# A change to a kernel

A Trainium2 kernel in raw Bass. Each change is traced through the code before it is run; then its result is given, and at the end why.

## The inputs

From the reference program:

~~~python
kernel_name = 'mk_seq_postln_d2_jaxref_r8_b38f14'
~~~

The reference program's inputs, by name, type and shape:

~~~text
L0_attn_x: float32 [1, 2048, 128]
L0_attn_w_qkv: float32 [3072, 128]
L0_attn_w_out: float32 [128, 1024]
L0_ffn_W1: float32 [128, 512]
L0_ffn_b1: float32 [512]
L0_ffn_W2: float32 [512, 128]
L0_ffn_b2: float32 [128]
L1_attn_dn_g: float32 [128]
L1_attn_dn_b: float32 [128]
L1_attn_gates_w: float32 [128, 384]
L1_attn_gates_b: float32 [384]
L1_attn_lr_w: float32 [128, 1]
L1_attn_lr_b: float32 [1]
L1_attn_out_w: float32 [128, 128]
L1_attn_out_b: float32 [128]
L1_attn_mn_g: float32 [128]
L1_attn_mn_b: float32 [128]
L1_attn_w1: float32 [128, 128]
L1_attn_b1: float32 [128]
L1_attn_w2: float32 [128, 128]
L1_attn_b2: float32 [128]
L1_ffn_routing_token: float32 [128]
L1_ffn_gamma_l: float32 [128]
L1_ffn_w1_l: float32 [64, 128]
L1_ffn_b1_l: float32 [64]
L1_ffn_w2_l: float32 [128, 64]
L1_ffn_b2_l: float32 [128]
L1_ffn_gamma_h: float32 [128]
L1_ffn_w1_h: float32 [512, 128]
L1_ffn_b1_h: float32 [512]
L1_ffn_w2_h: float32 [128, 512]
L1_ffn_b2_h: float32 [128]
~~~

## The kernel

This version passes the check below. Parts that the changes do not touch are left out, as marked.

~~~python
from contextlib import ExitStack
import numpy as np
import concourse.bass as bass
from concourse import mybir
F32 = mybir.dt.float32
F32R = mybir.dt.float32r
BF16 = mybir.dt.bfloat16
I32 = mybir.dt.int32
ALU = mybir.AluOpType
ACT = mybir.ActivationFunctionType
AX_X = mybir.AxisListType.X
P = 128
# ... lines 13 to 15 left out
def wait(eng, sem, value):
    if static(value) and value <= 0:
        return
    eng.wait_ge(sem, value)
# ... lines 20 to 26 left out
def window_masks(blocked):
# ... lines 28 to 31 left out
    return out.transpose(1, 0, 2).copy()
def square_masks(levels):
# ... lines 34 to 37 left out
    return np.stack(out).astype(np.float32).transpose(1, 0, 2).copy()
def build(nc, x, w_q, w_k, w_v, w_o, late_weights, row_vectors, kv_bias, out, late):
    T, C = x.shape
    INNER = w_v.shape[1]
    D = 64
    H = INNER // D
    NB = T // P
    G = 2
# ... lines 46 to 57 left out
    TG = T // 512
    GB = NB // TG
# ... lines 60 to 63 left out
    KVW = 2 * C + 1
# ... lines 65 to 68 left out
    NLEV = 5
    NH = NB // 2
# ... lines 71 to 84 left out
    assert 2 << NLEV == SQ and GB * TG == NB
# ... lines 86 to 97 left out
    squares_dram = nc.inline_tensor(square_masks(NLEV), name="square_masks").ap()
# ... lines 99 to 101 left out
    with ExitStack() as ctx:
        scope = [ctx]
        def sb(name, shape, dt=F32):
            return scope[0].enter_context(nc.sbuf_tensor(name, shape, dt))
        def bank(name):
            return ctx.enter_context(nc.psum_tensor(name, [P, 512], F32))
        def sem(name):
            return ctx.enter_context(nc.semaphore(name))
# ... lines 110 to 118 left out
        square_mask = sb("square_mask", [P, NLEV + 3, SQ])
        before = sb("before", [P, P])
# ... lines 121 to 137 left out
        xn = sb("xn", [P, NB, C])
        xnT = sb("xnT", [P, T])
        wv_high = sb("wv_high", [P, INNER], F32R)
        wv_low = sb("wv_low", [P, INNER], F32R)
        xv_high = sb("xv_high", [P, NB, P + D], F32R)
        xv_low = sb("xv_low", [P, NB, P + D], F32R)
        stat = sb("stat", [P, NB])
        mean2 = sb("mean2", [P, NB])
        rms = sb("rms", [P, NB])
        t_cos = sb("t_cos", [P, G, GH, P])
        t_sin = sb("t_sin", [P, G, GH, P])
        t_swap = sb("t_swap", [P, G, GH, P])
        qk = sb("qk", [P, G, GH, WINDOW + P])
        zeros = sb("zeros", [P, PAIRS, WINDOW])
        negative_max = sb("negative_max", [P, G, 2, PAIRS])
        inv_total = sb("inv_total", [P, G, 2, PAIRS])
        probs = sb("probs", [P, G, PAIRS, 2, KEYS])
        probsT = sb("probsT", [P, G, PAIRS, P])
        v_own = sb("v_own", [P, V_SLOTS, 2, H // 2, DV])
        v_before = sb("v_before", [P, 2, 2, H // 2, DV])
        o_sb = sb("o_sb", [P, G, PAIRS, 2, D])
        oT = sb("oT", [P, NCH, P])
        first.close()
        scope[0] = ctx
        XA = sb("XA", [P, NB, C])
        XB = sb("XB", [P, NB, C])
        xT = sb("xT", [P, T])
        XC = sb("XC", [P, NB, C])
        XD = sb("XD", [P, NB, C])
        XE = sb("XE", [P, NB, C])
        inverse_k = sb("inverse_k", [P, P])
        ones = sb("ones", [P, P])
        ones_bf = sb("ones_bf", [P, P], BF16)
        second = ExitStack()
        scope[0] = second
        kv = sb("kv", [P, NB, KVW + 3])
        keys_T = sb("keys_T", [P, NB, C])
        gram = sb("gram", [P, NB, SQ])
        gram_across = sb("gram_across", [P, NB, SQ])
        quarters_T = sb("quarters_T", [P, NLEV, NB, SQ])
        squares_inv = sb("squares_inv", [P, NB, SQ])
# ... lines 179 to 187 stand in the diff
        e_matrix = sb("e_matrix", [P, C])
        delta_bias = sb("delta_bias", [P, C])
        weighted_keys = keys_T
        second.close()
        scope[0] = ctx
        hid = sb("hid", [P, max(NF, NHF), T])
        light = sb("light", [P, T])
        token_scores = sb("token_scores", [P, NB])
        exp_scores = sb("exp_scores", [P, 2, NB])
        args = sb("args", [P, NB])
        log_in = sb("log_in", [P, 1])
        one = sb("one", [P, 1])
        a_unit = sb("a_unit", [P, 1])
        a_rebased = sb("a_rebased", [P, 1])
        escore = sb("escore", [P, NB])
        unread_minima = sb("unread_minima", [P, NB])
        unread_tests = sb("unread_tests", [P, DIGITS + 1, NB])
        partials = sb("partials", [P, 2])
        counts = sb("counts", [P, DIGITS], BF16)
        digit_widths = sb("digit_widths", [P, ROUNDS, DIGITS])
        tried = sb("tried", [P, DIGITS])
        ends = sb("ends", [P, 2])
        ends_max = sb("ends_max", [2, 1])
        ends_diagonal = sb("ends_diagonal", [2, 2])
        base = sb("base", [P, 1])
        log_a = sb("log_a", [P, 1])
        theta = sb("theta", [P, 1])
        low = sb("low", [P, 1])
        digit = sb("digit", [P, 1])
        need = sb("need", [P, 1])
        key = sb("key", [P, NB])
        strict = sb("strict", [P, NB])
        tie = sb("tie", [P, NB])
        tied = sb("tied", [P, NB])
        factor = sb("factor", [P, NB])
        tie_totals = sb("tie_totals", [NB, P])
        sel = sb("sel", [P, NB])
        score = sb("score", [P, NB])
        upper, lower = slice(0, SQ), slice(SQ, P)
        halves = (upper, lower)
        S_banks = ctx.enter_context(nc.psum_tensor("S", [P, 2, 512], F32))
        S = S_banks[:, :, 0:PAIRS * KEYS].rearrange("p e (m k) -> p e m k", m=PAIRS)
# ... lines 230 to 234 left out
        B = [S_banks[:, 0], S_banks[:, 1], QK[0][:], QK[1][:], PT[:], VY[:], O_banks[:, 0], O_banks[:, 1]]
# ... lines 236 to 257 left out
        xv_staged = sem("xv_staged")
        qk_zeroed = sem("qk_zeroed")
        v_ones = sem("v_ones")
        xv_split = sem("xv_split")
        wv_split = sem("wv_split")
        v_ps = sem("v_ps")
        v_kept = sem("v_kept")
        v_moved = [sem(f"v_moved{s}") for s in range(2)]
        o_ps = sem("o_ps")
        o_kept = sem("o_kept")
        oT_ps = sem("oT_ps")
        oT_done = sem("oT_done")
        y_ps = sem("y_ps")
        r1_done = sem("r1_done")
        inverse_totals_done = sem("inverse_totals_done")
        k_tail_kept = sem("k_tail_kept")
        wq_scaled = sem("wq_scaled")
        ld_late = sem("ld_late")
        roots_wanted = sem("roots_wanted")
        roots_done = sem("roots_done")
        second_roots_done = sem("second_roots_done")
        x1_ready = sem("x1_ready")
        x1_biased = sem("x1_biased")
        tokens_ready = sem("tokens_ready")
        channels_ps = sem("channels_ps")
        channels_kept = sem("channels_kept")
        hidden_ps = sem("hidden_ps")
        hidden_kept = sem("hidden_kept")
        ffn_ps = sem("ffn_ps")
        ffn_added = sem("ffn_added")
        kv_ps = sem("kv_ps")
        kv_done = sem("kv_done")
        keys_normalised = sem("keys_normalised")
        gram_ps = sem("gram_ps")
        gram_done = sem("gram_done")
        pairs_inverted = sem("pairs_inverted")
        quarters_masked = sem("quarters_masked")
        bx_ps = sem("bx_ps")
        bx_kept = sem("bx_kept")
        updates_ps = sem("updates_ps")
        inverses_updated = sem("inverses_updated")
        transposes_updated = sem("transposes_updated")
# ... lines 300 to 307 stand in the diff
        g_kept = sem("g_kept")
        z_ps = sem("z_ps")
        z_kept = sem("z_kept")
        e_ps = sem("e_ps")
        e_kept = sem("e_kept")
        delta_bias_ps = sem("delta_bias_ps")
        delta_bias_kept = sem("delta_bias_kept")
        delta_ps = sem("delta_ps")
        delta_added = sem("delta_added")
        mlp_base_done = sem("mlp_base_done")
        mlp_hidden_ps = sem("mlp_hidden_ps")
        mlp_hidden_kept = sem("mlp_hidden_kept")
        mlp_ps = sem("mlp_ps")
        mlp_added = sem("mlp_added")
        x3_ready = sem("x3_ready")
        light_base_done = sem("light_base_done")
        routing_scores_done = sem("routing_scores_done")
        light_hidden_ps = sem("light_hidden_ps")
        light_hidden_kept = sem("light_hidden_kept")
        heavy_hidden_ps = sem("heavy_hidden_ps")
        heavy_hidden_kept = sem("heavy_hidden_kept")
        light_ps = sem("light_ps")
        light_added = sem("light_added")
        heavy_ps = sem("heavy_ps")
        heavy_kept = sem("heavy_kept")
        ends_reduced = sem("ends_reduced")
        endsT_ps = sem("endsT_ps")
        ends_diagonal_done = sem("ends_diagonal_done")
        ends_ps = sem("ends_ps")
        partials_ready = sem("partials_ready")
        a_ps = sem("a_ps")
        counts_ready = sem("counts_ready")
        counts_ps = sem("counts_ps")
        arguments_ready = sem("arguments_ready")
        exponentials_ready = sem("exponentials_ready")
        log_wanted = sem("log_wanted")
        log_done = sem("log_done")
        key_done = sem("key_done")
        strict_done = sem("strict_done")
        strict_ps = sem("strict_ps")
        tie_done = sem("tie_done")
        ties_ps = sem("ties_ps")
# ... lines 350 to 370 left out
        def _(sp):
# ... lines 372 to 381 left out
            def move_v(b):
                sp.wait_ge(qk_zeroed, 3)
                sp.wait_ge(v_kept, G * b + G)
                wait(sp, o_ps, G * b - G)
# ... lines 386 to 438 left out
        def _(pe):
            half = lambda u: u % G
            block_of = lambda u: slice(u // G * P, u // G * P + P)
            def project_qk(u):
                for j, w in enumerate((wq, wk)):
                    wait(pe, rope_products_done, 2 * (u - 1) + j + 1)
# ... lines 445 to 448 left out
            def project_v(u):
                b = u // G
                pe.wait_ge(xv_split, u // UG + 1)
                wait(pe, r1_done, u - 4)
                wait(pe, v_kept, u)
                for e in range(2):
                    tok = slice(D * e, D * e + P)
                    f = slice((half(u) * 2 + e) * GH * D // 2, (half(u) * 2 + e + 1) * GH * D // 2)
                    to = VY[:, e * GH * D // 2:(e + 1) * GH * D // 2]
                    nc.tensor.matmul(to, xv_high[:, b, tok], wv_high[:, f], start=True, stop=False)
                    nc.tensor.matmul(to, xv_high[:, b, tok], wv_low[:, f], start=False, stop=False)
                    last = nc.tensor.matmul(to, xv_low[:, b, tok], wv_high[:, f], start=False, stop=True)
                last.then_inc(v_ps, 1)
            def scores(u):
                pe.wait_ge(rope_done, 2 * u + 2)
                wait(pe, max_done, 2 * u)
# ... lines 465 to 472 left out
            def transpose_probs(u):
                pe.wait_ge(exp_done, 2 * u + 2)
                wait(pe, oT_done, u - 1)
# ... lines 476 to 479 left out
            def attend(u):
# ... lines 481 to 483 left out
                wait(pe, o_kept, u)
# ... lines 485 to 500 left out
            def project_out(u):
# ... lines 502 to 505 left out
                wait(pe, r1_done, u)
# ... lines 507 to 546 left out
            tok = lambda n: slice(n * P, (n + 1) * P)
            grp = lambda q: slice(q * 512, (q + 1) * 512)
            def to_channels(stage, q, src, arrived, count):
                t = stage * TG + q
                pe.wait_ge(arrived, count)
                wait(pe, channels_kept, t - 1)
                for i in range(GB):
                    last = nc.tensor.transpose(B[t % 2][:, tok(i)], src(GB * q + i), ident[:])
                last.then_inc(channels_ps, 1)
            pe.wait_ge(ld_late, LATE_LOADS)
            def hidden1(q):
                pe.wait_ge(channels_kept, q + 1)
                for j in range(NF):
                    n = NF * q + j
                    wait(pe, hidden_kept, n - 3)
                    nc.tensor.matmul(B[2 + j], W["w_f1"][:, tok(j)], xT[:, grp(q)], start=True,
                                     stop=True).then_inc(hidden_ps, 1)
            def out1(q):
                pe.wait_ge(hidden_kept, NF * (q + 1))
                wait(pe, ffn_added, q - 1)
                for i in range(GB):
                    for j in range(NF):
                        last = nc.tensor.matmul(B[6 + q % 2][:, tok(i)], hid[:, j, tok(GB * q + i)],
                                                W["w_f2"][:, tok(j)], start=(j == 0), stop=(j == NF - 1))
# ... lines 571 to 580 left out
            def keys_and_values(q):
                pe.wait_ge(channels_kept, TG + q + 1)
                for n in range(GB * q, GB * q + GB):
                    wait(pe, kv_done, n - 3)
                    nc.tensor.matmul(B[2 + n % 4][:, 0:KVW], xT[:, tok(n)], W["w_kv"], start=True,
                                     stop=True).then_inc(kv_ps, 1)
            def key_products(q):
                pe.wait_ge(channels_kept, 2 * TG + q + 1)
                wait(pe, gram_done, q - 1)
                for i in range(GB):
                    n = GB * q + i
                    last = nc.tensor.matmul(B[6 + q % 2][:, tok(i)], keys_T[:, n, :], keys_T[:, n, :], start=True, stop=True)
# ... lines 593 to 598 left out
            for s in range(TG + 1):
                if s < TG:
                    to_channels(2, s, lambda n: kv[:, n, 0:C], keys_normalised, s + 1)
                if s >= 1:
                    key_products(s - 1)
            in_bank = lambda n: slice(SQ * (n % NH), SQ * (n % NH) + SQ)
            half_of = lambda i: range(NH * i, NH * i + NH)
            def first_products(l, i):
                pe.wait_ge(quarters_masked, 2 * l + i + 1)
                if l == 0:
                    pe.wait_ge(pairs_inverted, 2 * i + 1)
                wait(pe, inverses_updated, 2 * l + i - 1)
                wait(pe, bx_kept, 2 * l + i - 1)
                for n in half_of(i):
                    for h in halves:
                        last = nc.tensor.matmul(B[4 + i][h, in_bank(n)], quarters_T[h, l, n, :], squares_inv[h, n, :],
                                                start=True, stop=True)
                last.then_inc(bx_ps, 1)
            def second_products(l, i):
                pe.wait_ge(bx_kept, 2 * l + i + 1)
                if l == 0:
                    pe.wait_ge(pairs_inverted, 2 * i + 2)
                    pe.wait_ge(gram_done, TG)
                wait(pe, transposes_updated, 2 * l + i - 1)
                for n in half_of(i):
                    for h in halves if l < NLEV - 1 else halves[:1]:
                        last = nc.tensor.matmul(B[2 + i][h, in_bank(n)], squares_invT[h, n, :], bx[h, n, :], start=True, stop=True)
                last.then_inc(updates_ps, 1)
                for n in half_of(i):
                    for h in halves:
                        last = nc.tensor.matmul(B[6 + i][h, in_bank(n)], bx[h, n, :], squares_invT[h, n, :], start=True, stop=True)
                last.then_inc(updates_ps, 1)
            for l in range(NLEV):
                for i in range(2):
                    first_products(l, i)
                for i in range(2):
                    second_products(l, i)
            for i in range(2):
                pe.wait_ge(inverses_updated, 2 * NLEV - 1 + i)
                for n in half_of(i):
                    last = nc.tensor.matmul(B[4 + i][lower, in_bank(n)], gram_across[upper, n, :], squares_inv[upper, n, :],
                                            start=True, stop=True)
                last.then_inc(bx_ps, 1)
            for i in range(2):
                pe.wait_ge(bx_kept, 2 * NLEV + i + 1)
                pe.wait_ge(transposes_updated, 2 * NLEV - 1 + i)
                for n in half_of(i):
# ... lines 646 to 689 stand in the diff
            nc.tensor.matmul(B[3][:, 0:C], zT[:, 0:C], W["w_do"], start=True, stop=True).then_inc(e_ps, 1)
            pe.wait_ge(z_kept, 2)
            nc.tensor.matmul(B[4][:, 0:C], z_bias[:], W["w_do"], start=True, stop=True).then_inc(delta_bias_ps, 1)
            pe.wait_ge(e_kept, 1)
            for q in range(TG):
                if q == TG - 1:
                    pe.wait_ge(delta_bias_kept, 1)
                for i in range(GB):
                    last = nc.tensor.matmul(B[DELTA_BANKS[q]][:, tok(i)], xT[:, tok(GB * q + i)], e_matrix[:], start=True, stop=True)
                last.then_inc(delta_ps, 1)
            for s in range(TG + 2):
                if s < TG:
                    to_channels(3, s, lambda n: XB[:, n, :], mn_tokens_ready, s + 1)
                if 1 <= s <= TG:
                    q = s - 1
                    pe.wait_ge(channels_kept, 3 * TG + q + 1)
                    wait(pe, mlp_hidden_kept, q - 1)
                    nc.tensor.matmul(B[2 + q % 2], W["w_m1"], xT[:, grp(q)], start=True, stop=True).then_inc(mlp_hidden_ps, 1)
                if s >= 2:
                    q = s - 2
                    pe.wait_ge(mlp_hidden_kept, q + 1)
                    pe.wait_ge(delta_added, min(q + 1, 2))
                    wait(pe, mlp_added, q - 1)
                    for i in range(GB):
                        last = nc.tensor.matmul(B[6 + q % 2][:, tok(i)], hid[:, 0, tok(GB * q + i)], W["w_m2"],
                                                start=True, stop=True)
                    last.then_inc(mlp_ps, 1)
            def ffn_piece(p):
                side, q = PIECES[p // PIECES_EACH]
                part = p % PIECES_EACH
                half = part % 2
                if side == "in" and part < 2:
                    if half == 0:
                        pe.wait_ge(gains_folded, 2)
                        pe.wait_ge(channels_kept, 4 * TG + q + 1)
                        wait(pe, light_hidden_kept, q)
                    c = slice(q * 512 + 256 * half, q * 512 + 256 * half + 256)
                    last = nc.tensor.matmul(B[5][0:LF, 256 * half:256 * half + 256], W["w_l1"], xT[:, c],
                                            start=True, stop=True)
                    if half == 1:
                        last.then_inc(light_hidden_ps, 1)
                elif side == "in":
                    j = part // 2 - 1
                    n = NHF * q + j
                    if half == 0:
                        wait(pe, heavy_hidden_kept, n - 1)
                    c = slice(q * 512 + 256 * half, q * 512 + 256 * half + 256)
                    last = nc.tensor.matmul(B[3 + n % 2][:, 256 * half:256 * half + 256], W["w_h1"][:, tok(j)],
# ... lines 738 to 740 left out
                elif part < 2:
                    if half == 0:
                        pe.wait_ge(channels_kept, 5 * TG)
                        pe.wait_ge(light_hidden_kept, q + 1)
                        wait(pe, light_added, q)
                    for i in range(2 * half, 2 * half + 2):
                        last = nc.tensor.matmul(B[0][:, tok(i)], light[0:LF, tok(GB * q + i)], W["w_l2"][0:LF],
# ... lines 748 to 750 left out
                else:
                    i = part // 2 - 1
                    if part == 2:
                        pe.wait_ge(heavy_hidden_kept, NHF * (q + 1))
                        wait(pe, heavy_kept, q)
                    for j in range(NHF // 2 * half, NHF // 2 * (half + 1)):
                        last = nc.tensor.matmul(B[2][:, tok(i)], hid[:, j, tok(GB * q + i)], W["w_h2"][:, tok(j)],
# ... lines 758 to 811 left out
        def _(dve):
# ... lines 813 to 817 left out
            def rope_products(u):
                tok = slice(u // G * P, u // G * P + P)
                for j in range(2):
                    dve.wait_ge(qk_ps, 2 * u + j + 1)
                    wait(dve, rope_done, 2 * (u - 1))
                    for dst, table in ((t_cos, cos), (t_sin, sin)):
                        last = nc.vector.tensor_tensor(dst[:, u % G, PAIRS * j:PAIRS * j + PAIRS], QK[j][:].rearrange("p (m t) -> p m t", m=PAIRS),
                                                       table[:, tok].unsqueeze(1).broadcast_to([P, PAIRS, P]), ALU.mult)
                    last.then_inc(rope_products_done, 1)
            def mask_scores(u):
                dve.wait_ge(scores_done, u + 1)
                wait(dve, probsT_ps, u - 1)
                for e in range(2):
                    for m in range(PAIRS):
                        last = nc.vector.tensor_tensor_reduce(out=probs[:, u % G, m, e, :], in0=S[:, e, m, :],
                                                              in1=masks[:, min(u // G, 1), :], scale=-1.0, scalar=3e38, op0=ALU.add,
                                                              op1=ALU.min, accum_out=negative_max[:, u % G, e, m:m + 1])
                    last.then_inc(max_done, 1)
            def normalise(u):
                dve.wait_ge(o_ps, u + 1)
                wait(dve, oT_ps, u - 1)
# ... lines 839 to 850 left out
            def residual(u):
                b = u // G
                dve.wait_ge(y_ps, u + 1)
                wait(dve, r1_done, u)
                onto = x_sb if u % G == 0 else r1
                nc.vector.tensor_tensor(r1[:, b, :], onto[:, b, :], VY[:, 0:C], ALU.add).then_inc(r1_done, 1)
            roots = [0]
            mv_count = [0]
            def norm_request(src, q, meanwhile=lambda: None):
# ... lines 860 to 869 left out
                nc.vector.tensor_scalar(var_eps[:, GB * q:GB * q + GB], mean_var[:, GB * q:GB * q + GB, 1], EPS, None,
                                        ALU.add).then_inc(roots_wanted, 1)
# ... lines 872 to 885 left out
            bank4 = lambda b: B[b].rearrange("p (n c) -> p n c", n=GB)
            spread = lambda v: v.unsqueeze(1).broadcast_to([P, GB, C])
            dve.wait_ge(ld_x[0], 16)
            for n in range(GB):
                last = nc.vector.tensor_tensor_reduce(out=xn[:, n, :], in0=x_sb[:, n, :], in1=x_sb[:, n, :],
                                                      scale=1.0, scalar=0.0, op0=ALU.mult, op1=ALU.add,
# ... lines 892 to 924 left out
            for q in range(TG):
                dve.wait_ge(ffn_ps, q + 1)
                dve.wait_ge(x1_biased, q + 1)
                nc.vector.tensor_tensor(XC[:, grp(q)], bank4(6 + q % 2), XB[:, grp(q)], ALU.add).then_inc(ffn_added, 1)
# ... lines 929 to 933 left out
            def normalised_keys(q):
                dve.wait_ge(roots_done, roots[0] - TG + q + 1)
                nc.vector.tensor_tensor(kv[:, grp(q), 0:C], kv[:, grp(q), 0:C],
                                        rstd[:, grp(q)].unsqueeze(2).broadcast_to([P, GB, C]), ALU.mult).then_inc(keys_normalised, 1)
            roots[0] += TG
            for q in range(TG):
                for n in range(GB * q, GB * q + GB):
                    dve.wait_ge(kv_ps, n + 1)
                    nc.vector.tensor_tensor(kv[:, n, 0:KVW], B[2 + n % 4][:, 0:KVW], kv_bias_rows[:], ALU.add).then_inc(kv_done, 1)
# ... lines 943 to 945 left out
            normalised_keys(TG - 1)
            half_of = lambda i: slice(NH * i, NH * i + NH)
            bank8 = lambda b: B[b].rearrange("p (n k) -> p n k", n=NH)
            masked = lambda m: square_mask[:, m:m + 1, :].broadcast_to([P, NH, SQ])
            def mask_quarters(l, i):
                n = half_of(i)
                nc.vector.tensor_tensor(quarters_T[:, l, n], gram[:, n], masked(l), ALU.mult).then_inc(quarters_masked, 1)
            def invert_pairs(i):
                n = half_of(i)
                dve.wait_ge(gram_done, (i + 1) * TG // 2)
                nc.vector.tensor_tensor(squares_inv[:, n], gram[:, n], masked(NLEV + 1), ALU.mult).then_inc(dve_step, 1)
                nc.vector.tensor_tensor(squares_invT[:, n], gram[:, n], masked(NLEV), ALU.mult).then_inc(dve_step, 1)
                mask_quarters(0, i)
                count[0] += 2
                dve.wait_ge(dve_step, count[0])
                for t in (squares_inv, squares_invT):
                    nc.vector.tensor_tensor(t[:, n], t[:, n], masked(NLEV + 2), ALU.add).then_inc(pairs_inverted, 1)
            for i in range(2):
                invert_pairs(i)
            for l in range(NLEV):
                if l + 1 < NLEV:
                    for i in range(2):
                        mask_quarters(l + 1, i)
                if l < TG:
                    nc.vector.tensor_tensor(weighted_keys[:, grp(l)], kv[:, grp(l), 0:C],
                                            kv[:, grp(l), 2 * C:2 * C + 1].broadcast_to([P, GB, C]), ALU.mult).then_inc(weighted_keys_done, 1)
                if l == NLEV - 1:
                    dve.wait_ge(zeroed, 1)
                for i in range(2):
                    n = half_of(i)
                    dve.wait_ge(updates_ps, 4 * l + 2 * i + 1)
                    h = slice(0, P) if l < NLEV - 1 else upper
                    nc.vector.tensor_tensor(squares_inv[h, n], squares_inv[h, n], bank8(2 + i)[h], ALU.subtract).then_inc(inverses_updated, 1)
                    dve.wait_ge(updates_ps, 4 * l + 2 * i + 2)
                    if l < NLEV - 1:
                        last = nc.vector.tensor_tensor(squares_invT[:, n], squares_invT[:, n], bank8(6 + i), ALU.subtract)
                    else:
                        for h in halves:
                            last = nc.vector.tensor_tensor(invT[h, n, h], squares_invT[h, n], bank8(6 + i)[h], ALU.subtract)
                    last.then_inc(transposes_updated, 1)
            for i in range(2):
# ... lines 987 to 1000 stand in the diff
            nc.vector.tensor_tensor(delta_bias[:], B[4][:, 0:C], row["b_do"], ALU.add).then_inc(delta_bias_kept, 1)
            for q in range(TG):
                dve.wait_ge(delta_ps, q + 1)
                dve.wait_ge(delta_bias_added, q + 1)
                nc.vector.tensor_tensor(XD[:, grp(q)], bank4(DELTA_BANKS[q]), XC[:, grp(q)], ALU.add).then_inc(delta_added, 1)
                dve.wait_ge(delta_added, q + 1)
                norm_request(XD, q)
                if q >= 1:
                    standardise(XB, XD, q - 1, mn_tokens_ready)
            standardise(XB, XD, TG - 1, mn_tokens_ready)
            def routing_scores(q):
                dve.wait_ge(x3_ready, q + 1)
                for n in range(GB * q, GB * q + GB):
                    last = nc.vector.tensor_tensor_reduce(out=XC[:, n, :], in0=XA[:, n, :], in1=row["token"], scale=1.0,
                                                          scalar=0.0, op0=ALU.mult, op1=ALU.add, accum_out=token_scores[:, n:n + 1])
                last.then_inc(routing_scores_done, 1)
            for q in range(TG):
                dve.wait_ge(mlp_ps, q + 1)
                dve.wait_ge(mlp_base_done, q + 1)
                nc.vector.tensor_tensor(XE[:, grp(q)], bank4(6 + q % 2), XC[:, grp(q)], ALU.add).then_inc(mlp_added, 1)
                dve.wait_ge(mlp_added, q + 1)
                norm_request(XE, q, lambda: routing_scores(q - 2) if q >= 2 else None)
                if q >= 1:
                    standardise(XA, XE, q - 1, x3_ready)
            standardise(XA, XE, TG - 1, x3_ready)
            routing_scores(TG - 2)
            routing_scores(TG - 1)
            dve.wait_ge(routing_scores_done, TG)
            nc.vector.tensor_reduce(ends[:, 0:1], token_scores[:], AX_X, ALU.max).then_inc(ends_reduced, 1)
            nc.vector.tensor_reduce(ends[:, 1:2], token_scores[:], AX_X, ALU.max, apply_absolute_value=True).then_inc(ends_reduced, 1)
            def take_ffn(p):
                side, q = PIECES[p // PIECES_EACH]
                if side == "out" and p % PIECES_EACH == 1:
                    dve.wait_ge(light_ps, q + 1)
                    dve.wait_ge(light_base_done, q + 1)
                    nc.vector.tensor_tensor(XC[:, grp(q)], bank4(0), XC[:, grp(q)], ALU.add).then_inc(light_added, 1)
                if side == "out" and p % PIECES_EACH == PIECES_EACH - 1:
                    dve.wait_ge(heavy_ps, q + 1)
                    nc.vector.tensor_tensor(XE[:, grp(q)], bank4(2), spread(row["b_h2"]), ALU.add).then_inc(heavy_kept, 1)
            dve.wait_ge(endsT_ps, 1)
            chained(nc.vector.tensor_reduce(ends_max[:], B[6][0:2, 0:P], AX_X, ALU.max))
# ... lines 1042 to 1056 left out
            def try_values(r):
                if r == 0:
                    last = nc.vector.tensor_scalar(tried[:], digit_widths[:, r], low[:], None, ALU.add)
                else:
                    found_digit(r - 1)
                    last = nc.vector.tensor_scalar(tried[:], digit_widths[:, r], digit[:], low[:], ALU.add, ALU.add)
                last.then_inc(tried_done, 1)
            def count_reached(r):
                dve.wait_ge(tried_done, r + 1)
                for k in range(DIGITS):
                    last = nc.vector.tensor_scalar(unread_tests[:, k], token_scores[:], tried[:, k:k + 1], None, ALU.is_ge, ALU.add,
# ... lines 1068 to 1070 left out
            for i in range(DESCENT - 1):
# ... lines 1072 to 1083 left out
                nc.vector.tensor_scalar(unread_minima[:], exp_scores[:, used % 2], a_now, None, ALU.min, ALU.add,
                                        accum_out=partials[:, 0:1]).then_inc(partials_ready, 1)
                if i - 3 in REBASE:
                    dve.wait_ge(log_done, REBASE.index(i - 3) + 1)
                    chained(nc.vector.tensor_tensor(base[:], base[:], log_a[:], ALU.add))
# ... lines 1089 to 1091 left out
                else:
                    dve.wait_ge(tried_done, i // 2 + 1)
                    if i > 1:
                        count[0] += 1
                        nc.vector.tensor_tensor(low[:], low[:], digit[:], ALU.add).then_inc(dve_step, 1)
# ... lines 1097 to 1104 left out
            nc.vector.tensor_tensor(low[:], low[:], digit[:], ALU.add).then_inc(dve_step, 1)
            count_reached(ROUNDS - 1)
            found_digit(ROUNDS - 1)
            chained(nc.vector.tensor_tensor(low[:], low[:], digit[:], ALU.add))
            dve.wait_ge(log_done, len(REBASE) + 1)
            chained(nc.vector.tensor_tensor(theta[:], base[:], log_a[:], ALU.add))
# ... lines 1111 to 1114 left out
            nc.vector.tensor_scalar(strict[:], key[:], low[:], None, ALU.is_gt, ALU.add,
# ... lines 1116 to 1118 left out
            chained(nc.vector.tensor_scalar(factor[:], escore[:], -1.0, 1.0, ALU.mult, ALU.add))
            chained(nc.vector.tensor_tensor(factor[:], factor[:], escore[:], ALU.add))
            dve.wait_ge(strict_ps, 1)
            nc.vector.tensor_scalar(need[:], B[6][:, 0:1], -1.0, float(HEAVY), ALU.mult, ALU.add).then_inc(small_done, 1)
# ... lines 1123 to 1130 left out
            nc.vector.tensor_tensor(sel[:], sel[:], strict[:], ALU.add).then_inc(selection_done, 1)
            for q in range(TG):
                dve.wait_ge(weighted, q + 1)
                nc.vector.tensor_tensor(XE[:, grp(q)], XE[:, grp(q)], XC[:, grp(q)], ALU.add).then_inc(combined, 1)
# ... lines 1135 to 1142 left out
        def _(act):
# ... lines 1144 to 1149 left out
            def keep_probsT(u):
                act.wait_ge(probsT_ps, u + 1)
                wait(act, o_ps, u - 1)
                nc.scalar.copy(probsT[:, u % G], PT[:].rearrange("p (m q) -> p m q", m=PAIRS)).then_inc(probsT_done, 1)
            def keep_v(u):
# ... lines 1155 to 1159 left out
                nc.scalar.copy(v_own[:, b % V_SLOTS, :, PAIRS * h:PAIRS * h + PAIRS, 0:D],
                               VY[:].rearrange("p (e m d) -> p e m d", e=2, m=PAIRS)).then_inc(v_kept, 1)
            def keep_oT(u):
                act.wait_ge(oT_ps, u + 1)
                wait(act, y_ps, u - 1)
                nc.scalar.copy(oT[:, PAIRS * (u % G):PAIRS * (u % G) + PAIRS, :],
                               PT[:].rearrange("p (n q) -> p n q", n=PAIRS)).then_inc(oT_done, 1)
            def stage_x(q):
                own = xnT[:, 512 * q:512 * q + 512].rearrange("p (n t) -> p n t", n=GB)
                nc.scalar.copy(xv_high[:, GB * q:GB * q + GB, 0:P], own)
                nc.scalar.copy(xv_high[:, GB * q:GB * q + GB, P:P + D], own[:, :, 0:D]).then_inc(xv_staged, 1)
            def keep_xnT(q):
                act.wait_ge(xT_ps, q + 1)
                nc.scalar.copy(xnT[:, 512 * q:512 * q + 512], PT[:]).then_inc(xT_kept, 1)
# ... lines 1174 to 1177 left out
            for h in range(G):
                act.wait_ge(ld_qk[h], 32)
                nc.scalar.mul(half(wq, h), half(wq, h), SCALE).then_inc(wq_scaled, 1)
# ... lines 1181 to 1184 left out
            for h in range(G):
                w = slice(h * GH * D, (h + 1) * GH * D)
                last = nc.scalar.copy(wv_high[:, w].rearrange("p (e m d) -> p e m d", e=2, m=PAIRS),
# ... lines 1188 to 1216 left out
            bank4 = lambda b: B[b].rearrange("p (n c) -> p n c", n=GB)
            def from_transposes(stage, q, dst, scale=None, bias=None):
                t = stage * TG + q
                act.wait_ge(channels_ps, t + 1)
                if scale is None:
                    nc.scalar.copy(dst[:, grp(q)], B[t % 2]).then_inc(channels_kept, 1)
                else:
                    nc.scalar.activation(dst[:, grp(q)], B[t % 2], ACT.Identity, bias=bias, scale=scale).then_inc(channels_kept, 1)
            act.wait_ge(ld_late, LATE_LOADS)
            nc.scalar.mul(W["w_l1"], W["w_l1"], W["gam_l"]).then_inc(gains_folded, 1)
            nc.scalar.mul(W["w_h1"], W["w_h1"], W["gam_h"]).then_inc(gains_folded, 1)
            for q in range(TG + 1):
                if q < TG:
                    from_transposes(0, q, xT)
                if q >= 1:
                    for j in range(NF):
                        act.wait_ge(hidden_ps, NF * (q - 1) + j + 1)
                        nc.scalar.activation(hid[:, j, grp(q - 1)], B[2 + j], ACT.Relu,
                                             bias=W["b_f1"][:, j:j + 1]).then_inc(hidden_kept, 1)
            def scaled(q, stage, arrived):
                act.wait_ge(arrived, q + 1)
                act.wait_ge(second_roots_done, stage * TG + q + 1)
                for n in range(GB * q, GB * q + GB):
                    last = nc.scalar.mul(XB[:, n, :], XA[:, n, :], rstd2[:, n:n + 1])
                last.then_inc(tokens_ready, 1)
            def key_squares(q):
                for n in range(GB * q, GB * q + GB):
                    act.wait_ge(kv_done, n + 1)
                    last = nc.scalar.activation(XD[:, n, :], kv[:, n, 0:C], ACT.Square, accum_out=var_eps[:, n:n + 1])
                last.then_inc(roots_wanted, 1)
            for s in range(TG + 2):
                if s < TG:
                    scaled(s, 0, x2_ready)
                if 1 <= s <= TG:
                    from_transposes(1, s - 1, xT, W["dn_g"], W["dn_b"])
                if s >= 2:
                    key_squares(s - 2)
            khT_flat = keys_T[:].rearrange("p n c -> p (n c)")
            for s in range(TG + 1):
                if s < TG:
                    from_transposes(2, s, khT_flat)
                if s >= 1:
                    act.wait_ge(gram_ps, s)
                    n, products = slice(GB * s - GB, GB * s), bank4(6 + (s - 1) % 2)
                    for h in halves:
                        nc.scalar.copy(gram[h, n], products[h, :, h])
                    nc.scalar.copy(gram_across[upper, n], products[upper, :, lower]).then_inc(gram_done, 1)
            for l in range(NLEV + 1):
                for i in range(2):
# ... lines 1266 to 1277 stand in the diff
            nc.scalar.copy(z_bias[:], zT[:, C:C + 1].broadcast_to([P, C])).then_inc(z_kept, 1)
            act.wait_ge(e_ps, 1)
            nc.scalar.copy(e_matrix[:], B[3][:, 0:C]).then_inc(e_kept, 1)
            for s in range(TG + 1):
                if s < TG:
                    from_transposes(3, s, xT, W["mn_g"], W["mn_b"])
                if s >= 1:
                    act.wait_ge(mlp_hidden_ps, s)
                    nc.scalar.activation(hid[:, 0, grp(s - 1)], B[2 + (s - 1) % 2], ACT.Relu,
                                         bias=W["m_b1"]).then_inc(mlp_hidden_kept, 1)
            def activate(p):
                side, q = PIECES[p // PIECES_EACH]
                part = p % PIECES_EACH
                if side == "in" and part == 1:
                    act.wait_ge(light_hidden_ps, q + 1)
                    nc.scalar.activation(light[0:LF, grp(q)], B[5][0:LF, :], ACT.Gelu, bias=W["b_l1"][0:LF]).then_inc(light_hidden_kept, 1)
                elif side == "in" and part % 2 == 1:
                    j = part // 2 - 1
                    n = NHF * q + j
                    act.wait_ge(heavy_hidden_ps, n + 1)
                    nc.scalar.activation(hid[:, j, grp(q)], B[3 + n % 2], ACT.Gelu,
                                         bias=W["b_h1"][:, j:j + 1]).then_inc(heavy_hidden_kept, 1)
            def exponentials_of_scores(m):
                act.wait_ge(arguments_ready, m + 1)
                nc.scalar.activation(exp_scores[:, m % 2], args[:], ACT.Exp).then_inc(exponentials_ready, 1)
            def activate_pieces(ps):
                for p in ps:
                    activate(p)
            for q in range(2):
                scaled(q, 1, x3_ready)
                from_transposes(4, q, xT)
            scaled(2, 1, x3_ready)
            activate_pieces(range(0, 4))
            from_transposes(4, 2, xT)
            activate_pieces(range(4, 6))
            scaled(3, 1, x3_ready)
            exponentials_of_scores(0)
            activate_pieces(range(6, PIECES_EACH))
            from_transposes(4, 3, xT)
            activate_pieces(range(PIECES_EACH, BEFORE_DESCENT))
            for i in range(DESCENT):
# ... lines 1319 to 1328 left out
            for q in range(TG):
                act.wait_ge(heavy_kept, q + 1)
                for n in range(GB * q, GB * q + GB):
                    last = nc.scalar.mul(XE[:, n, :], XE[:, n, :], sel[:, n:n + 1])
                last.then_inc(weighted, 1)
            for q in range(TG):
# ... lines 1335 to 1340 left out
                for n in range(GB * q + VECTOR_SHARE, GB * q + GB):
                    last = nc.scalar.mul(XA[:, n, :], XA[:, n, :], rstd[:, n:n + 1])
                last.then_inc(share_done, 1)
        @block.gpsimd
        def _(pool):
            def rope_sum(u):
                h = u % G
                if u >= G:
                    pool.wait_ge(scores_done, u - G + 1)
                    pool.wait_ge(rope_done, 2 * (u - G) + 2)
                    nc.gpsimd.tensor_tensor(qk[:, h, PAIRS:, 0:WINDOW], qk[:, h, PAIRS:, P:P + WINDOW], zeros[:],
                                            ALU.add).then_inc(k_tail_kept, 1)
                pool.wait_ge(rope_products_done, 2 * u + 2)
                pool.wait_ge(swapped[h], 64 * (u // G + 1) + (64 if h == 0 else 0))
                wait(pool, k_tail_kept, u - G + 1)
                for j in range(2):
                    c = slice(PAIRS * j, PAIRS * j + PAIRS)
                    nc.gpsimd.tensor_tensor(qk[:, h, c, WINDOW:WINDOW + P], t_cos[:, h, c], t_swap[:, h, c],
                                            ALU.add).then_inc(rope_done, 1)
# ... lines 1360 to 1365 left out
            def inverse_rms(k, n0, n1):
                pool.wait_ge(squares_done, k)
                nc.gpsimd.tensor_scalar(mean2[:, n0:n1], stat[:, n0:n1], 1.0 / C, 1e-6, ALU.mult,
                                        ALU.add).then_inc(mean_squares_done, 1)
# ... lines 1370 to 1406 left out
            for q in range(TG):
                pool.wait_ge(x1_ready, q + 1)
                nc.gpsimd.tensor_tensor(XB[:, grp(q)], XA[:, grp(q)], spread(row["b_f2"]), ALU.add).then_inc(x1_biased, 1)
            nc.gpsimd.memset(invT[:], 0.0).then_inc(zeroed, 1)
# ... lines 1411 to 1413 left out
            for q in range(TG):
                inverse_root(q)
                second_root(q, ALU.add, EPS)
            for q in range(TG):
                inverse_root(q)
            pool.wait_ge(weighted_keys_done, TG)
            for q in range(TG):
                nc.gpsimd.tensor_tensor(XE[:, grp(q)], XA[:, grp(q)], spread(row["b_m2"]), ALU.add).then_inc(mlp_bias_added, 1)
            pool.wait_ge(mlp_bias_added, TG)
            pool.wait_ge(delta_bias_kept, 1)
            for q in range(TG):
                nc.gpsimd.tensor_tensor(XC[:, grp(q)], XA[:, grp(q)], spread(delta_bias[:]), ALU.add).then_inc(delta_bias_added, 1)
            def mlp_base(q):
                pool.wait_ge(delta_added, q + 1)
                nc.gpsimd.tensor_tensor(XC[:, grp(q)], XD[:, grp(q)], XE[:, grp(q)], ALU.add).then_inc(mlp_base_done, 1)
# ... lines 1429 to 1441 left out
            for q in range(TG):
                nc.gpsimd.tensor_tensor(XC[:, grp(q)], XA[:, grp(q)], spread(row["b_l2"]), ALU.add).then_inc(light_base_done, 1)
# ... lines 1444 to 1496 left out
~~~

## The check

Each version is built for the chip and then run in the instruction-level simulator with its race detector on. The run must end, and the outputs must be finite and agree with the reference within bounds. A version can fail by a data race, a semaphore race, a deadlock, NaN or inf, wrong values, a read of memory that it has not written, or a refusal by the build. The simulator fills memory that was never written with NaN and refuses most reads of bytes that still belong to an earlier tile.

## Change 1, to the kernel above

~~~diff
--- before.py
+++ after.py
@@ -179,9 +179,9 @@
         squares_invT = sb("squares_invT", [P, NB, SQ])
         bx = sb("bx", [P, NB, SQ])
         invT = sb("invT", [P, NB, P])
-        transitions = sb("transitions", [P, NB, 2 * C])
         state = sb("state", [P, NB, C])
-        corrections = sb("corrections", [P, NB, 2 * C])
+        updates = sb("updates", [P, NB, C])
+        minus_corrections_T = sb("minus_corrections_T", [P, NB, P])
         g_matrix = sb("g_matrix", [P, C])
         zT = sb("zT", [P, C + 1])
         z_bias = sb("z_bias", [P, C])
@@ -300,8 +300,8 @@
         corrections_ps = sem("corrections_ps")
         corrections_kept = sem("corrections_kept")
         weighted_keys_done = sem("weighted_keys_done")
-        transitions_ps = sem("transitions_ps")
-        transitions_kept = sem("transitions_kept")
+        chunk_ps = sem("chunk_ps")
+        chunk_kept = sem("chunk_kept")
         state_ps = sem("state_ps")
         state_kept = sem("state_kept")
         g_ps = sem("g_ps")
@@ -646,44 +646,44 @@
                     last = nc.tensor.matmul(B[2 + i][upper, in_bank(n)], bx[lower, n, :], invT[lower, n, lower],
                                             start=True, stop=True)
                 last.then_inc(updates_ps, 1)
-            for m in range(NB // 2):
-                wait(pe, corrections_kept, m - 1)
-                pe.wait_ge(inverses_updated, 2 * NLEV + m // (NH // 2) + 1)
-                for i in range(2):
-                    n = 2 * m + i
-                    last = nc.tensor.matmul(B[m % 2][:, 256 * i:256 * i + 256], invT[:, n, :], kv[:, n, 0:2 * C],
-                                            start=True, stop=True)
+            def correct_keys(q):
+                pe.wait_ge(inverses_updated, 2 * NLEV + q // 2 + 1)
+                wait(pe, corrections_kept, q - 1)
+                for i in range(GB):
+                    n = GB * q + i
+                    last = nc.tensor.matmul(B[q % 2][:, tok(i)], kv[:, n, 0:C], invT[:, n, :], start=True, stop=True)
                 last.then_inc(corrections_ps, 1)
-            for m in range(NB // 2):
-                pe.wait_ge(corrections_kept, m + 1)
-                pe.wait_ge(weighted_keys_done, m // 2 + 1)
-                wait(pe, transitions_kept, m - 1)
-                for i in range(2):
-                    n = 2 * m + i
-                    nc.tensor.matmul(B[2 + m % 2][:, 256 * i:256 * i + C], corrections[:, n, 0:C], kv[:, n, 0:C],
-                                     start=True, stop=True)
-                    last = nc.tensor.matmul(B[2 + m % 2][:, 256 * i + C:256 * i + 256], corrections[:, n, 0:C], weighted_keys[:, n, :],
-                                            start=True, stop=True)
-                last.then_inc(transitions_ps, 1)
+            def correct_values(n):
+                wait(pe, chunk_kept, n - 1)
+                pe.wait_ge(inverses_updated, 2 * NLEV + n // NH + 1)
+                last = nc.tensor.matmul(B[6 - 2 * (n % 2)][:, 0:C], invT[:, n, :], kv[:, n, C:2 * C], start=True, stop=(n == 0),
+                                        skip_group_check=True)
+                if n == 0:
+                    last.then_inc(chunk_ps, 1)
+            def weighted_sum(n):
+                nc.tensor.matmul(B[7][:, 0:C], weighted_keys[:, n, :], updates[:, n, :], start=(n == 0), stop=False,
+                                 skip_group_check=True)
+            correct_values(0)
+            correct_keys(0)
+            correct_values(1)
+            pe.wait_ge(weighted_keys_done, TG)
             for n in range(NB):
-                last = nc.tensor.matmul(B[7][:, 0:C], weighted_keys[:, n, :], corrections[:, n, C:], start=(n == 0), stop=False,
-                                        skip_group_check=True)
+                if n > 0:
+                    pe.wait_ge(corrections_kept, n // GB + 1)
+                    pe.wait_ge(state_kept, n)
+                    nc.tensor.matmul(B[6 - 2 * (n % 2)][:, 0:C], minus_corrections_T[:, n, :], state[:, n, :], start=False, stop=True,
+                                     skip_group_check=True).then_inc(chunk_ps, 1)
+                    weighted_sum(n - 1)
+                    if n % GB == 1 and n // GB + 1 < TG:
+                        correct_keys(n // GB + 1)
+                pe.wait_ge(chunk_kept, n + 1)
                 if n < NB - 1:
-                    wait(pe, state_kept, n - 1)
-                    last = nc.tensor.matmul(B[5 + n % 2][:, 0:C], kv[:, n, 0:C], corrections[:, n, C:], start=True, stop=(n == 0),
-                                            skip_group_check=True)
-                if n > 0:
-                    pe.wait_ge(transitions_kept, n // 2 + 1)
-                    pe.wait_ge(state_kept, n)
-                if 0 < n < NB - 1:
-                    last = nc.tensor.matmul(B[5 + n % 2][:, 0:C], transitions[:, n, 0:C], state[:, n, :], start=False, stop=True,
-                                            skip_group_check=True)
-                if n < NB - 1:
-                    last.then_inc(state_ps, 1)
-                if n > 0:
-                    last = nc.tensor.matmul(B[7][:, 0:C], transitions[:, n, C:], state[:, n, :], start=False, stop=(n == NB - 1),
-                                            skip_group_check=True)
-            last.then_inc(g_ps, 1)
+                    nc.tensor.matmul(B[5][:, 0:C], kv[:, n, 0:C], updates[:, n, :], start=(n == 0), stop=True,
+                                     skip_group_check=True).then_inc(state_ps, 1)
+                if 1 < n + 1 < NB:
+                    correct_values(n + 1)
+            nc.tensor.matmul(B[7][:, 0:C], weighted_keys[:, NB - 1, :], updates[:, NB - 1, :], start=False, stop=True,
+                             skip_group_check=True).then_inc(g_ps, 1)
             pe.wait_ge(g_kept, 1)
             nc.tensor.matmul(B[2][:, 0:C + 1], g_matrix[:], W["w_qT"], start=True, stop=True).then_inc(z_ps, 1)
             pe.wait_ge(z_kept, 1)
@@ -987,14 +987,12 @@
                 n = half_of(i)
                 dve.wait_ge(updates_ps, 4 * NLEV + i + 1)
                 nc.vector.tensor_scalar(invT[upper, n, lower], bank8(2 + i)[upper], -1.0, None, ALU.mult).then_inc(inverses_updated, 1)
-            for n in range(NB - 1):
-                dve.wait_ge(state_ps, n + 1)
-                if n == 0:
-                    last = nc.vector.tensor_copy(state[:, 1, :], B[5][:, 0:C])
-                else:
-                    dve.wait_ge(state_kept, n)
-                    last = nc.vector.tensor_tensor(state[:, n + 1, :], state[:, n, :], B[5 + n % 2][:, 0:C], ALU.add)
-                last.then_inc(state_kept, 1)
+            for n in range(NB):
+                dve.wait_ge(chunk_ps, n + 1)
+                nc.vector.tensor_copy(updates[:, n, :], B[6 - 2 * (n % 2)][:, 0:C]).then_inc(chunk_kept, 1)
+                if n < NB - 1:
+                    dve.wait_ge(state_ps, n + 1)
+                    nc.vector.tensor_copy(state[:, n + 1, :], B[5][:, 0:C]).then_inc(state_kept, 1)
             dve.wait_ge(g_ps, 1)
             nc.vector.tensor_copy(g_matrix[:], B[7][:, 0:C]).then_inc(g_kept, 1)
             dve.wait_ge(delta_bias_ps, 1)
@@ -1266,12 +1264,9 @@
                     act.wait_ge(bx_ps, 2 * l + i + 1)
                     h = slice(0, P) if l < NLEV else lower
                     nc.scalar.copy(bx[h, NH * i:NH * i + NH], B[4 + i][h].rearrange("p (n k) -> p n k", n=NH)).then_inc(bx_kept, 1)
-            for m in range(NB // 2):
-                act.wait_ge(corrections_ps, m + 1)
-                nc.scalar.copy(corrections[:, 2 * m:2 * m + 2], B[m % 2].rearrange("p (n c) -> p n c", n=2)).then_inc(corrections_kept, 1)
-            for m in range(NB // 2):
-                act.wait_ge(transitions_ps, m + 1)
-                nc.scalar.mul(transitions[:, 2 * m:2 * m + 2], B[2 + m % 2].rearrange("p (n c) -> p n c", n=2), -1.0).then_inc(transitions_kept, 1)
+            for q in range(TG):
+                act.wait_ge(corrections_ps, q + 1)
+                nc.scalar.mul(minus_corrections_T[:, GB * q:GB * q + GB], bank4(q % 2), -1.0).then_inc(corrections_kept, 1)
             act.wait_ge(z_ps, 1)
             nc.scalar.copy(zT[:], B[2][:, 0:C + 1]).then_inc(z_kept, 1)
             act.wait_ge(z_kept, 1)
~~~

### Trace

1. The diff, hunk by hunk.
- SBUF: `transitions` and `corrections` ([P, NB, 2C] each) go. `updates` [P, NB, C] and `minus_corrections_T` [P, NB, P] come.
- Semaphores: `transitions_ps`/`transitions_kept` go, `chunk_ps`/`chunk_kept` come.
- PE: new `correct_keys` (banks 0, 1), `correct_values` (banks 6, 4), `weighted_sum` (bank 7), and a recurrence accumulating in bank 5.
- DVE: per chunk, one copy into `updates` and one into `state`, with the old add and its self-wait removed.
- ACT: four scaled copies into `minus_corrections_T` replace two loops of eight.

2. Sizes. The calls `scaled(3, 1, x3_ready)` and `from_transposes(4, 3, xT)` give TG = 4, and `GB * TG == NB` with 512-column groups gives GB = 4, NB = 16, NH = 8. `tok(i)` and `bank4` give C = 128. Per partition 32 KiB leave and 16 KiB arrive, so space shrinks.

3. Is the algebra still the same? Before, `corrections` was invT^T·[K, V] = [W, U]. The state gained K^T·U − K^T·W·S, and g summed w^T·U − w^T·W·S.
Now `matmul(..., kv[:, n, 0:C], invT[:, n, :])` gives K^T·invT = W^T, a [128, 128] block, and ACT multiplies it by −1. With it as stationary operand, the product with `state` is −W·S. Added onto U it gives `updates` = U − W·S. Bank 5 adds K^T·updates, and bank 7 adds weighted_keys^T·updates. Both sums match, transposes and sign included.

4. Accumulation bits. Bank 6 at n = 0: start=True with no addition, right because S is zero. Bank 4 at n = 1: start=True in `correct_values(1)`, then start=False onto the same 128 columns, which adds. At n = 2, bank 6 restarts.
Bank 5: start=True only at n = 0, then start=False with stop=True each time. Could a stop end the sum? The Trainium skill's PSUM page says `last_mm` has no effect on the bits and that a synchronised read of a partial sum is allowed, and DVE reads do not alter bits. No other start touches bank 5 inside the loop, so S accumulates over chunks 0 to 14. Bank 7 starts at `weighted_sum(0)`, and nothing else writes it before the final stop.

5. First use of each bank.
- Bank 0: last read by ACT in stage 2; `key_products` waited on `channels_kept` 12.
- Banks 4 and 5: ACT's bx copies; PE waited on `bx_kept` 2*5+2 = 12.
- Banks 6 and 7: DVE's last subtractions; PE waited on `transposes_updated` 10.
These waits all stand before the new block and cover every reader.

6. Is invT whole when read? `correct_keys(0)` waits `inverses_updated` 11, which DVE increments with the upper/lower block of chunks 0–7. q = 2 waits 12, covering chunks 8–15. `correct_values(7)` waits 11 and `correct_values(8)` waits 12. The diagonal blocks are covered by `transposes_updated` 10, and the zero block by DVE's `zeroed` wait, which precedes its increments.

7. Trips of the recurrence.
- n = 0: `correct_values(0)` raises `chunk_ps` to 1. DVE copies updates[0], `chunk_kept` 1. PE passes and writes bank 5, `state_ps` 1. DVE copies state[1], `state_kept` 1.
- n = 1: PE waits `corrections_kept` 1 and `state_kept` 1, adds in bank 4, `chunk_ps` 2. `weighted_sum(0)` reads updates[0], already covered by `chunk_kept` 1. `correct_keys(1)` fills bank 1. Then `chunk_kept` 2, bank 5, `correct_values(2)`.
- n = 8: waits `corrections_kept` 3; that group was issued at n = 5. Bank 6 was filled by `correct_values(8)` after `chunk_kept` 7, when updates[6] had been read.
- n = 15: `corrections_kept` 4 (issued at n = 9), `state_kept` 15, `chunk_ps` 16, `weighted_sum(14)`, `chunk_kept` 16, no state product. Then the final product and `g_ps` 1.
DVE waits `state_ps` up to 15 and `chunk_ps` up to 16; both totals are produced. No cycle appears.

8. Is the bank 5 write at n ordered after DVE's read of it at n−1? `pe.wait_ge(state_kept, n)` precedes it in the same iteration, and that increment sits on the copy. Removing DVE's wait on `state_kept` is harmless: the copy no longer reads the previous state slot.

9. Banks 0 and 1 among `correct_keys`: q = 2 reuses bank 0 after `corrections_kept` 1, q = 3 reuses bank 1 after `corrections_kept` 2. While DVE reads bank b for chunk n, PE can only be in bank 7 or banks 0/1, since the other chunk bank and bank 5 come after `chunk_kept` n+1. While DVE reads bank 5, PE may write the next chunk's bank with U, a different bank. ACT reads only 0 or 1, never the one being filled.

10. Later banks. Bank 2 (z) and bank 3 (e) were last read by DVE for `inverses_updated` 11 and 12, both waited for. Bank 4 (delta bias) follows `chunk_kept` 16. `DELTA_BANKS` is left out, but all of banks 0, 1, 5, 6 have their last readers waited for by n = 15, bank 7 by `g_kept`. Stage 3 transposes into 0 and 1 follow `corrections_kept` 4.

11. Did removed waits carry anything else? `weighted_keys_done` is now awaited in full before the loop. DVE raised it to 4 by l = 3, well before. Pool's wait on it is unchanged.

12. Addresses move: everything after `invT` in the `second` scope shifts. Do `hid` and later tensors collide? Writes to `hid` in the MLP follow e, delta and the standardising chain, hence `g_ps` and all readers of `state`, `updates` and `minus_corrections_T`. `delta_bias` begins near 100,600 bytes into the scope. The later scope's `hid`, `light` and small tensors end near 77 KB even if NHF were 8, so pool's reads of it are clear. Attention tensors formerly beneath were consumed before x1.

13. Operands: ACT and DVE read fp32 PSUM and write SBUF, one PSUM input each; matmuls stay at 128 columns within a bank. `state[:, 0]` is unwritten and also unread, since n starts at 1 there.

14. Weighing: no fault was found. The riskiest new access is the repeated start=False accumulation in bank 5 between DVE reads, closed by `pe.wait_ge(state_kept, n)` and the single start at n = 0. The forecast is a pass, with small doubt left for omitted lines.

Verdict before the run: it passes the check (chance of passing: 91 in 100).

### Result

The version passed the check.

## Why change 1 passed

A near version failed with a data race:

~~~text
PsumBankConflict: PSUM bank conflict (core 0): DVE READ(QK1) and the earlier PE WRITE(QK1) both use PSUM bank 3, partitions 0-31, and nothing orders them: the earlier instruction is PE instruction #3558 and engine DVE is only synchronized with PE instructions through #3552.
Prior Instruction I-4670 :  PE Matmult wait:S[inverses_updated]>=11 out=[dt.float32@QK1_set:[[512, 128], [1, 128]]] in=[dt.float32@kv_set+388:[[4160, 128], [1, 128]], dt.float32@invT_set+128:[[2048, 128], [1, 128]]] start_tensor_calc=True stop_tensor_calc=False tile_size=(128, 128) tile_position=(0, 0) 
[cut]
~~~

From that version to this one:

~~~diff
--- before.py
+++ after.py
@@ -657,5 +657,5 @@
                 wait(pe, chunk_kept, n - 1)
                 pe.wait_ge(inverses_updated, 2 * NLEV + n // NH + 1)
-                last = nc.tensor.matmul(B[2 + n % 2][:, 0:C], invT[:, n, :], kv[:, n, C:2 * C], start=True, stop=(n == 0),
+                last = nc.tensor.matmul(B[6 - 2 * (n % 2)][:, 0:C], invT[:, n, :], kv[:, n, C:2 * C], start=True, stop=(n == 0),
                                         skip_group_check=True)
                 if n == 0:
@@ -672,5 +672,5 @@
                     pe.wait_ge(corrections_kept, n // GB + 1)
                     pe.wait_ge(state_kept, n)
-                    nc.tensor.matmul(B[2 + n % 2][:, 0:C], minus_corrections_T[:, n, :], state[:, n, :], start=False, stop=True,
+                    nc.tensor.matmul(B[6 - 2 * (n % 2)][:, 0:C], minus_corrections_T[:, n, :], state[:, n, :], start=False, stop=True,
                                      skip_group_check=True).then_inc(chunk_ps, 1)
                     weighted_sum(n - 1)
@@ -990,5 +990,5 @@
             for n in range(NB):
                 dve.wait_ge(chunk_ps, n + 1)
-                nc.vector.tensor_copy(updates[:, n, :], B[2 + n % 2][:, 0:C]).then_inc(chunk_kept, 1)
+                nc.vector.tensor_copy(updates[:, n, :], B[6 - 2 * (n % 2)][:, 0:C]).then_inc(chunk_kept, 1)
                 if n < NB - 1:
                     dve.wait_ge(state_ps, n + 1)
~~~

The tightest place is the bank chosen for `correct_values(1)`, issued before the loop. Its only effective wait is `inverses_updated` >= 11, because `wait(pe, chunk_kept, n - 1)` is 0 there. DVE raises 11 with its read of bank 2 and 12 with its read of bank 3, `bank8(2 + i)[upper]`.

The near version wrote `B[2 + n % 2]`, so n = 1 wrote bank 3 (QK1) while DVE's i = 1 read could still be pending. The message matches: the PE write waits `S[inverses_updated]>=11`, `kv_set+388` is 260 + 128 and `invT_set+128` is chunk 1. The DVE read is not named. It is likely the `tensor_scalar` for i = 1, synchronized only through PE #3552, likely the last update product. One, four and one matmuls then reach #3558.

The passing line uses `B[6 - 2 * (n % 2)]`: bank 6 for n = 0, bank 4 for n = 1. Bank 6's last DVE read is covered by `transposes_updated` 9, and bank 4's last ACT read by `bx_kept` 11. PE waits for both, and for 10 and 12, before the block.

The rule that two engines' accesses to one bank and quadrant need an order comes from the message and the PSUM page of the Trainium skill. Whether this version is clean on a chip is not run.

The trace in hindsight. The forecast was right. Step 5 decided it: it found the last readers of banks 4 and 6 and the waits that cover them. Step 6 gave the 11 and 12 thresholds that explain the near failure, though step 14 ranked bank 5 as the riskiest access instead.

Step 9 is false at n = 0: "PE can only be in bank 7 or banks 0/1". `correct_values(1)` stands before the loop and has no positive `chunk_kept` wait, so PE can write bank 4 while DVE reads bank 6. The banks differ, so the conclusion holds.

Step 12 rested on left-out values ("even if NHF were 8"). In step 10 `DELTA_BANKS` was left out. The pass shows that the check found no fault from either, and settles the doubt over the bank 5 sum in the simulator.

To carry over. When a rewritten loop reuses PSUM banks and issues a product early, check for each bank that the product's wait, or one that PE passed before it, covers that bank's own last reader, not only the neighbouring half's.
